# A change to a kernel

A Trainium2 kernel in raw Bass. Each change is traced through the code before it is run; then its result is given, and at the end why.

## The inputs

From the reference program:

~~~python
kernel_name = 'mk_adaln_attn_ffn_d1_seqx_r8_7aa033'
~~~

The reference program's inputs, by name, type and shape:

~~~text
x: float32 [4, 256, 128]
cond_1024: float32 [4, 128]
L0_cond_W_z: float32 [128, 128]
L0_cond_U_z: float32 [128, 128]
L0_cond_C_z: float32 [128, 128]
L0_cond_b_z: float32 [128]
L0_cond_W_r: float32 [128, 128]
L0_cond_U_r: float32 [128, 128]
L0_cond_C_r: float32 [128, 128]
L0_cond_b_r: float32 [128]
L0_cond_W: float32 [128, 128]
L0_cond_U: float32 [128, 128]
L0_cond_C: float32 [128, 128]
L0_cond_b: float32 [128]
L0_cond2_router_W: float32 [256, 8]
L0_cond2_router_bias: float32 [8]
L0_cond2_w1: float32 [128, 256]
L0_cond2_w3: float32 [128, 256]
L0_cond2_w2: float32 [256, 128]
L0_cond2_W1e: float32 [8, 128, 128]
L0_cond2_W2e: float32 [8, 128, 128]
L0_ffn_n1_w: float32 [128]
L0_ffn_n2_w: float32 [128]
L0_ffn_wq: float32 [128, 128]
L0_ffn_wk: float32 [128, 128]
L0_ffn_wv: float32 [128, 128]
L0_ffn_wo: float32 [128, 128]
L0_ffn_qn_w: float32 [8]
L0_ffn_kn_w: float32 [8]
L0_ffn_gate_w: float32 [4, 128]
L0_ffn_e0_up: float32 [256, 128]
L0_ffn_e0_down: float32 [128, 256]
L0_ffn_e1_w1: float32 [256, 128]
L0_ffn_e1_w2: float32 [256, 128]
L0_ffn_e1_down: float32 [128, 256]
L0_ffn_e2_l1: float32 [256, 128]
L0_ffn_e2_l2: float32 [256, 256]
L0_ffn_e2_l3: float32 [256, 256]
L0_ffn_e2_l4: float32 [128, 256]
L0_ffn_e3_down: float32 [128, 128]
L0_ffn_e3_up: float32 [256, 128]
L0_ffn_e3_out: float32 [128, 256]
~~~

## The kernel

This version passes the check below. Parts that the changes do not touch are left out, as marked.

~~~python
from contextlib import ExitStack
import concourse.bass as bass
from concourse import mybir
F32 = mybir.dt.float32
BF16 = mybir.dt.bfloat16
U32 = mybir.dt.uint32
ALU = mybir.AluOpType
ACT = mybir.ActivationFunctionType
X = mybir.AxisListType.X
P = 128
B, T, D = 4, 256, 128
TC = P // B
NC = T // TC
E1, E2 = 8, 4
HEADS, HD = 16, 8
G = 4
HG = HEADS // G
M_ZERO = 32
EPS = 1.1920929e-07
NEG = -1e30
FLT_MAX = 3.4028234663852886e38
REC = [("W_z", P), ("W_r", P), ("W", P), ("U_z", P), ("U_r", P), ("U", P), ("C_z", P), ("C_r", P), ("C", P)]
VEC = [("b_z", 1), ("b_r", 1), ("b", 1), ("n1", 1), ("n2", 1), ("cond", B), ("rbias", E1), ("qn", HD), ("kn", HD)]
CST = [("ident", P), ("inv", NC * TC), ("head_f", HEADS), ("head_p", HG), ("pick_t", TC), ("count8", 8),
       ("mask", (2 * NC - 1) * TC)]
MIX = [("rw_x", E1), ("rw_c", E1), ("w1", 2 * P), ("w3", 2 * P), ("w2", 2 * P), ("up", E1 * P), ("down", E1 * P)]
FFN = [("wq", P), ("wk", P), ("wv", P), ("wo", P),
# ... lines 28 to 31 left out
    at, found = 0, {}
# ... lines 33 to 36 left out
def build(nc, xT, rec, vec, cst, mix, ffn, out):
    with ExitStack() as ctx:
        def sb(name, *shape, dt=F32):
            return ctx.enter_context(nc.sbuf_tensor(name, [P, *shape], dt))
        def bank(name):
            return ctx.enter_context(nc.psum_tensor(name, [P, 512], F32))
        def sem(name):
            return ctx.enter_context(nc.semaphore(name))
# ... lines 45 to 49 left out
        def part(pack, name, lo=0, n=None):
            t, found = packs[pack]
            a, b = found[name]
            return t[:, a + lo:(b if n is None else a + lo + n)]
# ... lines 54 to 69 left out
        x1 = sb("x1", P)
        x1t = sb("x1t", P)
        sm = sb("sm", 64)
        ix1, ix2 = sb("ix1", 8, dt=U32), sb("ix2", 8, dt=U32)
        comb = sb("comb", E1)
        th_sh, s_a, s_h = sb("th_sh", 2, P), sb("s_a", 2, P), sb("s_h", 2, P)
        ge = sb("ge", E1, P)
        acc = sb("acc", P)
        x2 = sb("x2", P)
        sq = sb("sq", 2 * P)
        rs = sb("rs", 8)
        hn, hn_f = sb("hn", P), sb("hn_f", P)
        ss_h, r_h = sb("ss_h", 2 * HEADS), sb("r_h", 2 * HEADS)
        q_n, q_s, k_n = sb("q_n", P), sb("q_s", P), sb("k_n", P)
        v_n, k_f, q_f = sb("v_n", P), sb("k_f", P), sb("q_f", B, TC)
# ... lines 85 to 103 left out
        bk_r, bk_z, bk_h = bank("bk_r"), bank("bk_z"), bank("bk_h")
        b0, b1, b2, b3, b4 = (bank(f"b{i}") for i in range(5))
# ... lines 106 to 111 left out
        names = """r_acc z_acc h_acc r_act z_act h_act g_ready kept_ready new_ready h_ready run_ready left""".split()
        R = [{n: sem(f"{n}_{k}") for n in names} for k in ("even", "odd")]
        cleared = sem("cleared")
        names = """mean_ready x1_ready lg_ps nl_ready sig_e dchain dchain2 dchain3 e_ready comb_ready x1t_ps x1t_ready sh_ps sh_th sa_ready
            sh_ready up_ps ge_ready shd_ps dn_ps acc_ready x2_ready ms_ready r1_ready hn_ready hn_ps hnf_ready qk_ps v_ps
            sq_ready ssh_ready rh_ready qn_ready qs_ready kn_ready qt_ps kt_ps qm_ready qf_ready kf_ready vn_ready kc_ready vc_ready
            sc_ps nmax_ready pe_ready pt_ps pt_ready pv_ps inv_ready aom_ready ao_ps aof_ready wo_ps x3_ready
            ms2_ready r2_ready xn_ready xn_ps xnf_ready gt_ps ge_nl ge_e wts_ready hid_ps hid_ready e1_ps
            e1_th ea_ready eh_ready o_ps moe_ready base_ready x3c_ready fin_free parts_done""".split()
        S = {n: sem(n) for n in names}
# ... lines 122 to 126 left out
        def pacer(*programs):
            due = [next(p, None) for p in programs]
            def advance(step):
                for n, p in enumerate(programs):
                    while due[n] is not None and due[n] <= step:
                        due[n] = next(p, None)
            return advance
        def merge(*programs, after=None):
            advance = pacer(*programs)
            for t in range(2 * TC):
                advance((t + 1) / 2 - 0.25)
                advance((t + 1) / 2 - 0.05)
                if after:
                    after((t + 1) / 2)
        def earlier(program, steps):
            for step in program:
                yield step - steps
        LOOPS = ((2, 2 + NC // 2, NC // 2), (2 + NC // 2, NC, NC - 2))
        def begin(engine, name, go, n):
            engine.wait_ge(go, n)
            engine.sem_inc(begun[name], 1)
# ... lines 148 to 155 left out
        def chunks(engine, name, one_pass):
            def both(c, k, nk):
                begin(engine, name, cleared, c - 1)
                one_pass(c, R[k], R[1 - k], nk)
            one_pass(0, R[0], None, None)
            one_pass(1, R[1], R[0], None)
            for lo, hi, nk in LOOPS:
                with engine.Fori(lo, hi - 1, 2) as c:
                    both(c, 0, nk)
                    both(c + 1, 1, nk)
        ALL = 1e9
        WINDOW, WINDOW_BOTH, WINDOW_TAIL = 1000, 1300, 0
        def bcast(ap, axis, shape):
            return ap.unsqueeze(axis).to_broadcast(shape)
        def tile_cols(tile):
            return bass.ds(tile * P, P)
        @block.tensor
        def _(pe):
            streamed = [0]
            window = [WINDOW]
            def keep_clock(bk):
                while streamed[0] < window[0]:
                    n = min(3 * P, window[0] - streamed[0])
                    mm(bk[:, P:P + n], idle[:, 0:P], idle[:, 0:n], start=False)
                streamed[0] = 0
            def table_load():
                streamed[0] -= 3000
            def mm(o, w, r, start=True, stop=True):
                streamed[0] += o.free_size() * w.shape[0] * (4 if w.dtype == F32 else 1) // P
                return pe.matmul(o, w, r, start=start, stop=stop, skip_group_check=True)
            def transpose(o, x):
                streamed[0] += P
                return pe.transpose(o, x, ident)
# ... lines 189 to 191 left out
            def at(bk, t):
                return bk[:, t:P:TC]
            def gru(advance, c, R, before):
                streamed[0] = 0
                for t in range(TC):
                    if t == 0 and not before:
                        mm(at(bk_r, t), u_half[:, 1, :], h2[:, 0, :], start=False).then_inc(R["r_acc"], 1)
                    else:
                        last, n = (R, t) if t else (before, TC)
                        pe.wait_ge(last["kept_ready"], n)
                        mm(at(bk_r, t), u_half[:, 3, :], kept[:, t % 2, :], start=False)
                        advance(t - 0.4)
                        keep_clock(bk_r)
                        pe.wait_ge(last["new_ready"], n)
                        mm(at(bk_r, t), u_half[:, 1, :], new[:, t % 2, :], start=False).then_inc(R["r_acc"], 1)
                        pe.wait_ge(last["h_ready"], n)
                    mm(at(bk_z, t), u_half[:, 0, :], h2[:, t % 2, :], start=False).then_inc(R["z_acc"], 1)
                    if t == 0:
                        if before:
                            pe.wait_ge(before["h_act"], TC)
                        fill(2, bk_h, c)
                    enter(pe, "pe", t, c)
                    advance(t + 0.1 if t < TC - 1 else ALL)
                    leave(pe, t, before)
                    keep_clock(bk_h)
                    pe.wait_ge(R["g_ready"], t + 1)
                    mm(at(bk_h, t), u_half[:, 2, :], g_in[:, t % 2, :], start=False).then_inc(R["h_acc"], 1)
                pe.wait_ge(R["r_act"], TC)
                fill(1, bk_r, c + 1)
                pe.wait_ge(R["z_act"], TC)
                fill(0, bk_z, c + 1)
            def setup():
                yield 20.1
                pe.wait_ge(in_mix, 16)
                pe.wait_ge(cr_ready, 1)
                mm(b1[:, 0:E1], cond_rep[:, :, :], part("mix", "rw_c")).then_inc(rc_ps, 1)
            def part1(i):
                yield 0.6
                pe.wait_ge(S["x1_ready"], 1)
                mm(b0[:, 0:E1], x1[:, :], part("mix", "rw_x")).then_inc(S["lg_ps"], 1)
                transpose(b1[:, 0:P], x1[:, :]).then_inc(S["x1t_ps"], 1)
                for e in range(E1):
                    yield 1.1 + e / 2
                    if e < 2:
                        pe.wait_ge(S[("nl_ready", "x1t_ready")[e]], 1)
                    else:
                        pe.wait_ge(S["ge_ready"], e - 1)
                    mm((b0, b1)[e % 2][:, 0:P], part("mix", "up", e * P, P), x1[:, :]).then_inc(S["up_ps"], 1)
                for j, bk in enumerate((b0, b1)):
                    yield 5.1 + j
                    pe.wait_ge(S["ge_ready"], E1 - 1 + j)
                    mm(bk[:, 0:P], part("mix", "w1", j * P, P), x1[:, :])
                    yield 5.6 + j
                    mm(bk[:, P:2 * P], part("mix", "w3", j * P, P), x1[:, :]).then_inc(S["sh_ps"], 1)
                yield 7.6
                pe.wait_ge(S["sh_ready"], 2)
                mm(b0[:, 0:P], s_h[:, 0, :], part("mix", "w2", 0, P), stop=False)
                yield 8.1
                mm(b0[:, 0:P], s_h[:, 1, :], part("mix", "w2", P, P), start=False).then_inc(S["shd_ps"], 1)
                for e in range(E1):
                    yield 8.6 + e / 2
                    if e == 0:
                        pe.wait_ge(S["ge_ready"], E1)
                    else:
                        pe.wait_ge(S["acc_ready"], e)
                    mm((b1, b0)[e % 2][:, 0:P], ge[:, e, :], part("mix", "down", e * P, P)).then_inc(S["dn_ps"], 1)
                yield 14.6
                pe.wait_ge(S["hn_ready"], 1)
                transpose(b0[:, 0:P], hn[:, :]).then_inc(S["hn_ps"], 1)
                yield 15.1
                pe.wait_ge(S["hnf_ready"], 1)
                mm(b1[:, 0:P], hn_f[:, :], part("ffn", "wq"))
                mm(b1[:, P:2 * P], hn_f[:, :], part("ffn", "wk")).then_inc(S["qk_ps"], 1)
                yield 15.6
                mm(b0[:, 0:P], hn_f[:, :], part("ffn", "wv")).then_inc(S["v_ps"], 1)
                yield 20.6
                pe.wait_ge(S["vn_ready"], 1)
                pe.wait_ge(S["kn_ready"], 1)
                transpose(b0[:, 0:P], k_n[:, :]).then_inc(S["kt_ps"], 1)
                yield 21.1
                pe.wait_ge(S["qs_ready"], 1)
                transpose(b1[:, 0:P], q_s[:, :]).then_inc(S["qt_ps"], 1)
            def attention(i, nk, banks=(b2,)):
                keys = nk * TC
                ao = b4[:, :].rearrange("p (b g f) -> p b g f", b=B, g=G)
                rounds = (nk + 3) // 4
                def scores(m):
                    if m == 0:
                        pe.wait_ge(S["kc_ready"], 1)
# ... lines 281 to 304 left out
                              v_c[:, (c * G + g) * P:(c * G + g + 1) * P], start=(c == 0), stop=(c == nk - 1))
                    if c == nk - 1:
                        last.then_inc(S["pv_ps"], 1)
                lead = 1.5 * (len(banks) - 1)
                pieces = [(4.6 + 1.5 * m - lead, scores, (m,)) for m in range(2 * G)]
                for g in range(G):
                    at = 7.6 + 3 * g
                    pieces += [(at + (1.0, 2.0, 2.5, 3.0)[c // 2], values, (g, c)) for c in range(nk)]
                    pieces += [(at + (0.5, 2.0)[n], turn, (g, n)) for n in range(rounds)]
                if lead == 0:
                    pieces.append((5.6, table_load, ()))
                for at, piece, args in sorted(pieces, key=lambda p: p[0]):
                    yield round(at, 1)
                    piece(*args)
# ... lines 319 to 335 left out
                def f(name, k=0):
                    return part("ffn", name, k * P, P)
# ... lines 338 to 405 left out
            chunks(pe, "pe", one_pass)
            def busy(*levels):
                def after(step):
                    window[0] = [n for start, n in levels if step > start][-1]
                    keep_clock(bk_h)
                return after
            begin(pe, "pe", parts_go, NC)
            merge(part1(NC - 1), attention(NC - 2, NC, (b2, bk_z)), after=busy((0, 0)))
            pe.drain().then_inc(S["parts_done"], 1)
            streamed[0] = -8500
            keep_clock(bk_h)
            begin(pe, "pe", parts_go, NC + 1)
            merge(earlier(mixture((b0, b1, bk_r), apart=True), 23), attention(NC - 1, NC, (b2, bk_z)), after=busy((0, 0)))
            pe.drain().then_inc(S["parts_done"], 1)
            begin(pe, "pe", parts_go, NC + 2)
            merge(earlier(mixture(apart=True), 23), after=busy((0, 0)))
        @block.scalar
        def _(act):
            def at(bk, t):
                return bk[:, t:P:TC]
            def gru(advance, c, R, before):
                for t in range(TC):
                    act.wait_ge(R["r_acc"], t + 1)
                    act.activation(tr[:, t % 2, :], at(bk_r, t), ACT.Tanh, scale=0.5).then_inc(R["r_act"], 1)
                    act.wait_ge(R["z_acc"], t + 1)
                    act.activation(tz[:, t % 2, :], at(bk_z, t), ACT.Tanh, scale=0.5).then_inc(R["z_act"], 1)
                    enter(act, "act", t, c)
                    advance(t + 0.3 if t < TC - 1 else ALL)
                    leave(act, t, before)
                    act.wait_ge(R["h_acc"], t + 1)
                    act.activation(th[:, t % 2, :], at(bk_h, t), ACT.Tanh).then_inc(R["h_act"], 1)
                    if t < TC - 1:
                        advance(t + 0.7)
            def part1(i):
                yield 1.3
                act.wait_ge(S["base_ready"], 1)
                act.wait_ge(S["x1t_ps"], 1)
                act.copy(x1t[:, :], b1[:, 0:P]).then_inc(S["x1t_ready"], 1)
                for e in range(E1):
                    yield 1.3 + e // 2 + 0.4 * (e % 2)
                    act.wait_ge(S["up_ps"], e + 1)
                    act.activation(ge[:, e, :], (b0, b1)[e % 2][:, 0:P], ACT.Gelu).then_inc(S["ge_ready"], 1)
                for j, bk in enumerate((b0, b1)):
                    yield 5.7 + j
                    act.wait_ge(S["sh_ps"], j + 1)
                    act.activation(th_sh[:, j, :], bk[:, 0:P], ACT.Tanh, scale=0.5).then_inc(S["sh_th"], 1)
                yield 14.7
                act.wait_ge(S["hn_ps"], 1)
                act.copy(hn_f[:, :], b0[:, 0:P]).then_inc(S["hnf_ready"], 1)
                yield 15.7
                act.wait_ge(S["qk_ps"], 1)
                act.activation(sq[:, :], b1[:, 0:2 * P], ACT.Square).then_inc(S["sq_ready"], 1)
                yield 16.3
                act.wait_ge(S["v_ps"], 1)
                act.copy(v_n[:, :], b0[:, 0:P]).then_inc(S["vn_ready"], 1)
                yield 20.7
                act.wait_ge(S["kt_ps"], 1)
                act.copy(k_f[:, :], b0[:, 0:P]).then_inc(S["kf_ready"], 1)
                yield 21.3
                act.wait_ge(S["qt_ps"], 1)
                act.copy(q_f[:, :, :], b1[:, 0:P].rearrange("p (b t) -> p b t", b=B)).then_inc(S["qf_ready"], 1)
            def attention(i, nk, banks=(b2,)):
                keys = nk * TC
                rounds = (nk + 3) // 4
                yield 0.7
                act.copy(k_c[:, tile_cols(i)], k_f[:, :]).then_inc(S["kc_ready"], 1)
                def cache_v(b):
                    rows = slice(TC * b, TC * (b + 1))
                    act.copy(v_c[rows, bass.ds(i * (G * P), G * P)].rearrange("p (g b f) -> p g b f", g=G, b=B)[:, :, b, :],
                             v_n[rows, :].rearrange("p (g f) -> p g f", g=G)).then_inc(S["vc_ready"], 1)
                def exps(n):
                    g, b = n // B, n % B
                    act.wait_ge(S["nmax_ready"], n // 2 + 1)
                    if b == 0 and g >= 2:
                        act.wait_ge(S["pt_ps"], (g - 1) * rounds)
                    o = p_e[:, g % 2, :].rearrange("p (c b t) -> p c b t", b=B, t=TC)[:, 0:nk, b, :]
                    cols = slice((n % 2) * keys, (n % 2 + 1) * keys)
                    act.activation(o, banks[n // 2 % len(banks)][:, cols].rearrange("p (c t) -> p c t", t=TC), ACT.Exp,
                                   bias=nmax[:, n:n + 1],
                                   accum_out=psum_r[:, b * G + g:b * G + g + 1]).then_inc(S["pe_ready"], 1)
                def spread(g, n, m):
                    act.wait_ge(S["pt_ps"], g * rounds + n + 1)
                    if g >= 2 and n == 0 and m == 0:
                        act.wait_ge(S["pv_ps"], g - 1)
                    if 4 * n + 2 * m < nk:
                        lo = n * 512 + m * 256
                        act.copy(p_t[:, g % 2, lo:lo + 256], b3[:, m * 256:m * 256 + 256]).then_inc(S["pt_ready"], 1)
                for g in range(G + 1):
                    at = 5.3 + 3 * g
                    yield at
                    if g < G:
                        exps(4 * g)
                    if g:
                        spread(g - 1, 0, 0)
                    yield at + 0.4
                    if g < G:
                        exps(4 * g + 1)
                    if g == 0:
                        yield at + 0.7
                        cache_v(0)
                        cache_v(1)
                    else:
                        spread(g - 1, 0, 1)
                    if g < G:
                        yield at + 1.4
                        exps(4 * g + 2)
                    if g and rounds == 2:
                        yield at + 1.4
                        spread(g - 1, 1, 0)
                    if g < G:
                        yield at + 2.0
                        exps(4 * g + 3)
                    if g == 0:
                        yield at + 2.4
                        cache_v(2)
                        cache_v(3)
                    if g and rounds == 2:
                        yield at + 2.0
                        spread(g - 1, 1, 1)
                yield 21.3
                act.wait_ge(S["ao_ps"], 1)
                act.copy(ao_f[:, :], b2[:, 0:P]).then_inc(S["aof_ready"], 1)
            def mixture(banks=(b2, b3, b4), apart=False):
                ba, bb, bc = banks
                yield 23.7
                act.wait_ge(S["xn_ps"], 1)
                act.copy(xn_f[:, :], ba[:, 0:P]).then_inc(S["xnf_ready"], 1)
                def gelu(n):
                    act.wait_ge(S["hid_ps"], n + 1)
                    act.activation(gf[:, n, :], (ba, bb)[n % 2][:, 0:P], ACT.Gelu).then_inc(S["hid_ready"], 1)
                def tanh(j):
                    act.wait_ge(S["e1_ps"], j + 1)
                    act.activation(th_e[:, j, :], bc[:, 0:P], ACT.Tanh, scale=0.5).then_inc(S["e1_th"], 1)
                yield 24.3
                gelu(0)
                yield 24.7
                gelu(1)
                gelu(2)
                yield 25.3
                gelu(3)
                tanh(0)
                yield 25.7
                gelu(4)
                yield 26.3
                gelu(5)
                tanh(1)
                yield 26.7
                gelu(6)
                yield 27.3
                gelu(7)
                gelu(8)
                yield 27.7
                gelu(9)
                yield 28.3
                gelu(10)
# ... lines 561 to 565 left out
                    gru(pacer(part1(0)) if before else pacer(), c, R, before)
            chunks(act, "act", one_pass)
            begin(act, "act", parts_go, NC)
            merge(part1(NC - 1), attention(NC - 2, NC, (b2, bk_z)))
            act.drain().then_inc(S["parts_done"], 1)
            begin(act, "act", parts_go, NC + 1)
            merge(earlier(mixture((b0, b1, bk_r), apart=True), 23), attention(NC - 1, NC, (b2, bk_z)))
            act.drain().then_inc(S["parts_done"], 1)
            begin(act, "act", parts_go, NC + 2)
            merge(earlier(mixture(apart=True), 23))
        @block.vector
        def _(dve):
            def gru(advance, c, R, before):
                def add_run(t):
                    dve.wait_ge(R["h_ready"], t + 1)
                    if t >= 1:
                        dve.wait_ge(R["run_ready"], t)
                    prev = (t - 1) % TC
                    dve.tensor_tensor(run[:, :, t], run[:, :, prev], h2[:, (t + 1) % 2, :],
                                      ALU.add).then_inc(R["run_ready"], 1)
                for t in range(TC):
                    h, nxt = h2[:, t % 2, :], (t + 1) % 2
                    dve.wait_ge(R["r_act"], t + 1)
                    if t >= 1:
                        dve.wait_ge(R["h_ready"], t)
                    elif before:
                        dve.wait_ge(before["h_ready"], TC)
                    dve.scalar_tensor_tensor(g_in[:, t % 2, :], tr[:, t % 2, :], 1.0, h, ALU.add,
                                             ALU.mult).then_inc(R["g_ready"], 1)
                    enter(dve, "dve", t, c)
                    advance(t + 0.2)
                    if t >= 1:
                        add_run(t - 1)
                    dve.wait_ge(R["z_act"], t + 1)
                    dve.scalar_tensor_tensor(kept[:, nxt, :], tz[:, t % 2, :], 1.0, h, ALU.subtract,
                                             ALU.mult).then_inc(R["kept_ready"], 1)
                    advance(t + 0.4 if t < TC - 1 else ALL)
                    leave(dve, t, before)
                    dve.wait_ge(R["h_act"], t + 1)
                    dve.scalar_tensor_tensor(new[:, nxt, :], tz[:, t % 2, :], 1.0, th[:, t % 2, :], ALU.add,
                                             ALU.mult).then_inc(R["new_ready"], 1)
                    dve.wait_ge(R["new_ready"], t + 1)
                    dve.scalar_tensor_tensor(h2[:, nxt, :], kept[:, nxt, :], -0.5, new[:, nxt, :], ALU.mult,
                                             ALU.add).then_inc(R["h_ready"], 1)
                    if t < TC - 1:
                        advance(t + 0.8)
                add_run(TC - 1)
            def chained(name):
                count = [0]
                def step(ins):
                    count[0] += 1
                    ins.then_inc(S[name], 1)
                def after():
                    dve.wait_ge(S[name], count[0])
                return step, after
            count8 = part("cst", "count8")
            def setup():
                yield 15.8
                dve.wait_ge(in_ffn, 16)
                for lo, hi, w in (("wq", "wv", "n1"), ("gate", "e3_down", "n2")):
                    t, found = packs["ffn"]
                    cols = t[:, found[lo][0]:found[hi][1]]
                    dve.tensor_scalar(cols, cols, part("vec", w), None, ALU.mult).then_inc(dve_setup, 1)
                    yield 17.8
                yield 21.4
                dve.wait_ge(rc_ps, 1)
                dve.tensor_copy(route_c[:, :], b1[:, 0:E1]).then_inc(dve_setup, 1)
            def part1(i, last_run, alone=False):
# ... lines 634 to 641 left out
                yield 0.4
                dve.wait_ge(S["mean_ready"], 1)
                dve.tensor_tensor(x1[:, :], mean[:, :, :].rearrange("p b t -> p (b t)"), x_sb[:, tile_cols(i)],
                                  ALU.add).then_inc(S["x1_ready"], 1)
                nl, e1, s, sel, mx, first, mask, q = (sm[:, 8 * k:8 * k + 8] for k in range(8))
                yield 0.8
                dve.wait_ge(S["lg_ps"], 1)
                dve.scalar_tensor_tensor(nl, b0[:, 0:E1], -1.0, route_c[:, :], ALU.mult,
                                         ALU.subtract).then_inc(S["nl_ready"], 1)
                def swiglu(j, bk):
                    yield 5.8 + j
                    dve.wait_ge(S["sh_th"], j + 1)
                    dve.scalar_tensor_tensor(s_a[:, j, :], th_sh[:, j, :], 1.0, bk[:, 0:P], ALU.add,
                                             ALU.mult).then_inc(S["sa_ready"], 1)
                    yield 6.2 + j
                    dve.wait_ge(S["sa_ready"], j + 1)
                    dve.tensor_tensor(s_h[:, j, :], s_a[:, j, :], bk[:, P:2 * P], ALU.mult).then_inc(S["sh_ready"], 1)
                yield 3.2
                dve.wait_ge(S["sig_e"], 1)
                step(dve.tensor_scalar(e1, e1, 1.0, None, ALU.add))
                yield 3.4
# ... lines 663 to 680 left out
                after()
                den, ok = q[:, 0:1], q[:, 1:2]
                step(dve.scalar_tensor_tensor(sel, mask, 1.0, s, ALU.mult, ALU.mult, accum_out=den))
                yield from swiglu(0, b0)
                yield 6.2
                after()
                step(dve.tensor_scalar(ok, den, 1e-9, None, ALU.is_gt))
                step(dve.tensor_scalar(q[:, 2:3], den, 1e-9, None, ALU.add))
                yield 6.4
                after()
                step(dve.reciprocal(q[:, 3:4], q[:, 2:3]))
                step(dve.tensor_scalar(q[:, 4:5], ok, -0.5, 0.5, ALU.mult, ALU.add))
                yield from swiglu(1, b1)
                after()
                step(dve.tensor_tensor(q[:, 5:6], q[:, 3:4], ok, ALU.mult))
                yield 7.4
                step(dve.tensor_scalar(first, mask, q[:, 4:5], None, ALU.mult))
                yield 7.8
                after()
                dve.scalar_tensor_tensor(comb[:, :], sel, q[:, 5:6], first, ALU.mult,
                                         ALU.add).then_inc(S["comb_ready"], 1)
                yield 8.4
                dve.wait_ge(S["shd_ps"], 1)
                dve.tensor_scalar(acc[:, :], b0[:, 0:P], 0.5, None, ALU.mult).then_inc(S["acc_ready"], 1)
                dve.wait_ge(S["comb_ready"], 1)
                for e in range(E1):
                    yield 8.8 + e / 2
                    dve.wait_ge(S["dn_ps"], e + 1)
                    dve.wait_ge(S["acc_ready"], e + 1)
                    dve.scalar_tensor_tensor(acc[:, :], (b1, b0)[e % 2][:, 0:P], comb[:, e:e + 1], acc[:, :], ALU.mult,
                                             ALU.add).then_inc(S["acc_ready"], 1)
                yield 12.8
                dve.wait_ge(S["acc_ready"], E1 + 1)
                dve.wait_ge(S["base_ready"], 1)
                dve.tensor_scalar(x2[:, :], acc[:, :], 1.0 / 3.0, None, ALU.mult).then_inc(S["x2_ready"], 1)
                yield 13.2
                dve.wait_ge(S["x2_ready"], 1)
# ... lines 718 to 721 left out
                dve.tensor_scalar(rs[:, 1:2], rs[:, 0:1], 1.0 / D, EPS, ALU.mult, ALU.add).then_inc(S["ms_ready"], 1)
                yield 14.2
                dve.wait_ge(S["r1_ready"], 1)
                dve.tensor_scalar(hn[:, :], x2[:, :], rs[:, 2:3], None, ALU.mult).then_inc(S["hn_ready"], 1)
# ... lines 726 to 729 left out
                after()
                dve.tensor_scalar(ss_h[:, :], ss_h[:, :], 1.0 / HD, EPS, ALU.mult, ALU.add).then_inc(S["ssh_ready"], 1)
                def heads(ap):
                    return ap.rearrange("p (h d) -> p h d", d=HD)
                yield 19.8
                dve.wait_ge(S["rh_ready"], 1)
                dve.tensor_tensor(heads(k_n[:, :]), heads(b1[:, P:2 * P]), bcast(r_h[:, HEADS:], 2, [P, HEADS, HD]),
                                  ALU.mult).then_inc(S["kn_ready"], 1)
                yield 20.2
                dve.tensor_tensor(heads(q_n[:, :]), heads(b1[:, 0:P]), bcast(r_h[:, 0:HEADS], 2, [P, HEADS, HD]),
                                  ALU.mult).then_inc(S["qn_ready"], 1)
                yield 20.8
                dve.wait_ge(S["qn_ready"], 1)
                dve.tensor_tensor(q_s[:, :], q_n[:, :], qk_scale[:, :], ALU.mult).then_inc(S["qs_ready"], 1)
            def attention(i, nk, banks=(b2,), late=False):
                step, after = chained("dchain2")
                keys = nk * TC
                def take_over(at):
                    yield at[0]
                    dve.tensor_copy(x3[:, :], x2[:, :]).then_inc(S["x3c_ready"], 1)
                    yield at[1]
                    dve.tensor_tensor(base[:, :], x2[:, :], x1t[:, :], ALU.add).then_inc(S["base_ready"], 1)
                if not late:
                    yield from take_over((0.8, 1.2))
                for m in range(2 * G):
                    yield 4.8 + 1.5 * m + (0.1 if m % 2 else 0.0)
                    dve.wait_ge(S["sc_ps"], m + 1)
                    dve.tensor_reduce(nmax[:, 2 * m:2 * m + 2], banks[m % len(banks)][:, 0:2 * keys].rearrange("p (n k) -> p n k", n=2),
                                      X, ALU.max, negate=True).then_inc(S["nmax_ready"], 1)
                yield 17.2
                dve.wait_ge(S["pe_ready"], B * G)
                dve.reciprocal(inv_sum[:, :], psum_r[:, :]).then_inc(S["inv_ready"], 1)
                if late:
                    yield from take_over((18.2, 18.4))
                for h in range(HG):
                    yield (19.8, 20.2, 20.4, 20.8)[h]
                    dve.wait_ge(S["inv_ready"], 1)
                    dve.wait_ge(S["pv_ps"], G)
                    o = ao_m[:, :, :, h * HD:(h + 1) * HD].rearrange("p b g d -> p (b g) d")
                    s_ = b4[:, :].rearrange("p (n f) -> p n f", f=32)[:, :, h * HD:(h + 1) * HD]
                    dve.scalar_tensor_tensor(o, s_, part("cst", "head_p", h, 1), bcast(inv_sum[:, :], 2, [P, 16, HD]),
                                             ALU.mult, ALU.mult).then_inc(S["aom_ready"], 1)
                yield 21.8
                dve.wait_ge(S["wo_ps"], 1)
                dve.wait_ge(S["x3c_ready"], 1)
                dve.tensor_tensor(x3[:, M_ZERO:], x3[:, M_ZERO:], b3[:, M_ZERO:P], ALU.add).then_inc(S["x3_ready"], 1)
                dve.wait_ge(S["base_ready"], 1)
                dve.tensor_tensor(base[:, M_ZERO:], base[:, M_ZERO:], b3[:, M_ZERO:P], ALU.add).then_inc(S["base_ready"], 1)
                yield 22.2
                dve.wait_ge(S["x3_ready"], 1)
                step(dve.scalar_tensor_tensor(sq2[:, :], x3[:, :], 1.0, x3[:, :], ALU.mult, ALU.mult,
                                              accum_out=rs2[:, 3:4]))
                yield 22.4
                after()
                dve.tensor_scalar(rs2[:, 4:5], rs2[:, 3:4], 1.0 / D, EPS, ALU.mult, ALU.add).then_inc(S["ms2_ready"], 1)
                yield 23.4
                dve.wait_ge(S["r2_ready"], 1)
                dve.tensor_scalar(xn[:, :], x3[:, :], rs2[:, 5:6], None, ALU.mult).then_inc(S["xn_ready"], 1)
# ... lines 788 to 790 left out
                def swiglu(j, at):
                    yield at[0]
                    dve.wait_ge(S["e1_th"], j + 1)
                    dve.scalar_tensor_tensor(e_a[:, j, :], th_e[:, j, :], 1.0, bc[:, 0:P], ALU.add,
                                             ALU.mult).then_inc(S["ea_ready"], 1)
                    yield at[1]
                    dve.wait_ge(S["ea_ready"], j + 1)
                    dve.tensor_tensor(e_h[:, j, :], e_a[:, j, :], bc[:, P:2 * P], ALU.mult).then_inc(S["eh_ready"], 1)
# ... lines 799 to 883 left out
                    gru(pacer(part1(0, before, alone=True) if before else setup()), c, R, before)
            chunks(dve, "dve", one_pass)
            begin(dve, "dve", parts_go, NC)
            merge(part1(NC - 1, R[1]), attention(NC - 2, NC, (b2, bk_z)))
            dve.drain().then_inc(S["parts_done"], 1)
            begin(dve, "dve", parts_go, NC + 1)
            merge(earlier(mixture((b0, b1, bk_r), apart=True), 23), attention(NC - 1, NC, (b2, bk_z), late=True))
            dve.drain().then_inc(S["parts_done"], 1)
            begin(dve, "dve", parts_go, NC + 2)
            merge(earlier(mixture(apart=True), 23))
# ... lines 894 to 902 left out
                pool.tensor_tensor(sm[:, 8:16], e_const[:, :], sm[:, 0:8], ALU.pow).then_inc(S["sig_e"], 1)
            def part1():
                pool.wait_ge(S["ms_ready"], 1)
                pool.tensor_tensor(rs[:, 2:3], rs[:, 1:2], neg_half[:, 0:1], ALU.pow).then_inc(S["r1_ready"], 1)
                pool.wait_ge(S["ssh_ready"], 1)
                pool.tensor_tensor(r_h[:, :], ss_h[:, :], neg_half[:, :], ALU.pow).then_inc(S["rh_ready"], 1)
# ... lines 909 to 996 left out
def kernel(**inputs):
# ... lines 998 to 1002 left out
    def rows(w):
        return np.concatenate(np.split(w, w.shape[0] // P, axis=0), axis=1)
    def square(w):
        return np.concatenate([w[k * P:(k + 1) * P, j * P:(j + 1) * P] for j in range(2) for k in range(2)], axis=1)
# ... lines 1007 to 1012 left out
    mix = [a[m + "router_W"][:P], a[m + "router_W"][P:], a[m + "w1"], a[m + "w3"], rows(a[m + "w2"]),
           *a[m + "W1e"], *a[m + "W2e"]]
    ffn = [a[f + "wq"].T, a[f + "wk"].T, a[f + "wv"].T, a[f + "wo"].T,
           a[f + "gate_w"].T, a[f + "e0_up"].T, a[f + "e1_w1"].T, a[f + "e1_w2"].T, a[f + "e2_l1"].T, a[f + "e3_down"].T,
           rows(a[f + "e0_down"].T), rows(a[f + "e1_down"].T), square(a[f + "e2_l2"].T), square(a[f + "e2_l3"].T),
           rows(a[f + "e2_l4"].T), a[f + "e3_up"].T, rows(a[f + "e3_out"].T)]
# ... lines 1019 to 1023 left out
    aps = [nc.dram_tensor(n, v.shape, mb.dt.float32, kind="ExternalInput").ap() for n, v in arrays.items()]
    out = nc.dram_tensor("out", (NC, P, D), mb.dt.float32, kind="ExternalOutput").ap()
# ... lines 1026 to 1029 left out
~~~

## The check

Each version is built for the chip and then run in the instruction-level simulator with its race detector on. The run must end, and the outputs must be finite and agree with the reference within bounds. A version can fail by a data race, a semaphore race, a deadlock, NaN or inf, wrong values, a read of memory that it has not written, or a refusal by the build. The simulator fills memory that was never written with NaN and refuses most reads of bytes that still belong to an earlier tile.

## Change 1, to the kernel above

~~~diff
--- before.py
+++ after.py
@@ -112,8 +112,8 @@
         names = """r_acc z_acc h_acc r_act z_act h_act g_ready kept_ready new_ready h_ready run_ready left""".split()
         R = [{n: sem(f"{n}_{k}") for n in names} for k in ("even", "odd")]
         cleared = sem("cleared")
-        names = """mean_ready x1_ready lg_ps nl_ready sig_e dchain dchain2 dchain3 e_ready comb_ready x1t_ps x1t_ready sh_ps sh_th sa_ready
-            sh_ready up_ps ge_ready shd_ps dn_ps acc_ready x2_ready ms_ready r1_ready hn_ready hn_ps hnf_ready qk_ps v_ps
+        names = """mean_ready x1_ready nl_ready sig_e dchain dchain2 dchain3 e_ready comb_ready x1t_ps x1t_ready sh_ps sh_th sa_ready
+            sh_ready up_ps ge_ready shd_ps dn_ps acc_ready x2_ready ms_ready r1_ready hn_ready hn_ps hnf_ready qkv_ps
             sq_ready ssh_ready rh_ready qn_ready qs_ready kn_ready qt_ps kt_ps qm_ready qf_ready kf_ready vn_ready kc_ready vc_ready
             sc_ps nmax_ready pe_ready pt_ps pt_ready pv_ps inv_ready aom_ready ao_ps aof_ready wo_ps x3_ready
             ms2_ready r2_ready xn_ready xn_ps xnf_ready gt_ps ge_nl ge_e wts_ready hid_ps hid_ready e1_ps
@@ -141,6 +141,7 @@
         def earlier(program, steps):
             for step in program:
                 yield step - steps
+        SCORES = (b2, b1)
         LOOPS = ((2, 2 + NC // 2, NC // 2), (2 + NC // 2, NC, NC - 2))
         def begin(engine, name, go, n):
             engine.wait_ge(go, n)
@@ -228,50 +229,47 @@
             def part1(i):
                 yield 0.6
                 pe.wait_ge(S["x1_ready"], 1)
-                mm(b0[:, 0:E1], x1[:, :], part("mix", "rw_x")).then_inc(S["lg_ps"], 1)
-                transpose(b1[:, 0:P], x1[:, :]).then_inc(S["x1t_ps"], 1)
+                mm(b0[:, 0:E1], x1[:, :], part("mix", "rw_x"))
+                transpose(b0[:, P:2 * P], x1[:, :]).then_inc(S["x1t_ps"], 1)
                 for e in range(E1):
-                    yield 1.1 + e / 2
-                    if e < 2:
-                        pe.wait_ge(S[("nl_ready", "x1t_ready")[e]], 1)
+                    yield 1.6 + e / 2
+                    if e == 0:
+                        pe.wait_ge(S["nl_ready"], 1)
+                        pe.wait_ge(S["x1t_ready"], 1)
                     else:
-                        pe.wait_ge(S["ge_ready"], e - 1)
-                    mm((b0, b1)[e % 2][:, 0:P], part("mix", "up", e * P, P), x1[:, :]).then_inc(S["up_ps"], 1)
-                for j, bk in enumerate((b0, b1)):
-                    yield 5.1 + j
-                    pe.wait_ge(S["ge_ready"], E1 - 1 + j)
-                    mm(bk[:, 0:P], part("mix", "w1", j * P, P), x1[:, :])
-                    yield 5.6 + j
-                    mm(bk[:, P:2 * P], part("mix", "w3", j * P, P), x1[:, :]).then_inc(S["sh_ps"], 1)
-                yield 7.6
+                        pe.wait_ge(S["ge_ready"], e)
+                    mm(b0[:, 0:P], part("mix", "up", e * P, P), x1[:, :]).then_inc(S["up_ps"], 1)
+                for j in range(2):
+                    yield (5.6, 7.1)[j]
+                    pe.wait_ge(S[("ge_ready", "sh_ready")[j]], (E1, 1)[j])
+                    mm(b0[:, 0:P], part("mix", "w1", j * P, P), x1[:, :])
+                    mm(b0[:, P:2 * P], part("mix", "w3", j * P, P), x1[:, :]).then_inc(S["sh_ps"], 1)
+                yield 8.1
                 pe.wait_ge(S["sh_ready"], 2)
                 mm(b0[:, 0:P], s_h[:, 0, :], part("mix", "w2", 0, P), stop=False)
-                yield 8.1
                 mm(b0[:, 0:P], s_h[:, 1, :], part("mix", "w2", P, P), start=False).then_inc(S["shd_ps"], 1)
                 for e in range(E1):
                     yield 8.6 + e / 2
-                    if e == 0:
-                        pe.wait_ge(S["ge_ready"], E1)
-                    else:
-                        pe.wait_ge(S["acc_ready"], e)
-                    mm((b1, b0)[e % 2][:, 0:P], ge[:, e, :], part("mix", "down", e * P, P)).then_inc(S["dn_ps"], 1)
+                    pe.wait_ge(S["acc_ready"], e + 1)
+                    mm(b0[:, 0:P], ge[:, e, :], part("mix", "down", e * P, P)).then_inc(S["dn_ps"], 1)
                 yield 14.6
                 pe.wait_ge(S["hn_ready"], 1)
                 transpose(b0[:, 0:P], hn[:, :]).then_inc(S["hn_ps"], 1)
                 yield 15.1
                 pe.wait_ge(S["hnf_ready"], 1)
-                mm(b1[:, 0:P], hn_f[:, :], part("ffn", "wq"))
-                mm(b1[:, P:2 * P], hn_f[:, :], part("ffn", "wk")).then_inc(S["qk_ps"], 1)
-                yield 15.6
-                mm(b0[:, 0:P], hn_f[:, :], part("ffn", "wv")).then_inc(S["v_ps"], 1)
+                mm(b0[:, 0:P], hn_f[:, :], part("ffn", "wv"))
+                mm(b0[:, P:2 * P], hn_f[:, :], part("ffn", "wq"))
+                mm(b0[:, 2 * P:3 * P], hn_f[:, :], part("ffn", "wk")).then_inc(S["qkv_ps"], 1)
                 yield 20.6
                 pe.wait_ge(S["vn_ready"], 1)
                 pe.wait_ge(S["kn_ready"], 1)
+                pe.wait_ge(S["qn_ready"], 1)
                 transpose(b0[:, 0:P], k_n[:, :]).then_inc(S["kt_ps"], 1)
                 yield 21.1
                 pe.wait_ge(S["qs_ready"], 1)
-                transpose(b1[:, 0:P], q_s[:, :]).then_inc(S["qt_ps"], 1)
-            def attention(i, nk, banks=(b2,)):
+                pe.wait_ge(S["kf_ready"], 1)
+                transpose(b0[:, P:2 * P], q_s[:, :]).then_inc(S["qt_ps"], 1)
+            def attention(i, nk, banks=SCORES):
                 keys = nk * TC
                 ao = b4[:, :].rearrange("p (b g f) -> p b g f", b=B, g=G)
                 rounds = (nk + 3) // 4
@@ -305,14 +303,12 @@
                               v_c[:, (c * G + g) * P:(c * G + g + 1) * P], start=(c == 0), stop=(c == nk - 1))
                     if c == nk - 1:
                         last.then_inc(S["pv_ps"], 1)
-                lead = 1.5 * (len(banks) - 1)
-                pieces = [(4.6 + 1.5 * m - lead, scores, (m,)) for m in range(2 * G)]
+                pieces = [(6.1, table_load, ())]
                 for g in range(G):
-                    at = 7.6 + 3 * g
-                    pieces += [(at + (1.0, 2.0, 2.5, 3.0)[c // 2], values, (g, c)) for c in range(nk)]
-                    pieces += [(at + (0.5, 2.0)[n], turn, (g, n)) for n in range(rounds)]
-                if lead == 0:
-                    pieces.append((5.6, table_load, ()))
+                    at = 4.6 + 3 * g
+                    pieces += [(at, scores, (2 * g,)), (at + 1.0, scores, (2 * g + 1,))]
+                    pieces += [(at + (3.5, 4.5, 5.0, 5.5)[c // 2], values, (g, c)) for c in range(nk)]
+                    pieces += [(at + (2.5, 4.5)[n], turn, (g, n)) for n in range(rounds)]
                 for at, piece, args in sorted(pieces, key=lambda p: p[0]):
                     yield round(at, 1)
                     piece(*args)
@@ -410,12 +406,12 @@
                     keep_clock(bk_h)
                 return after
             begin(pe, "pe", parts_go, NC)
-            merge(part1(NC - 1), attention(NC - 2, NC, (b2, bk_z)), after=busy((0, 0)))
+            merge(part1(NC - 1), attention(NC - 2, NC), after=busy((0, 0)))
             pe.drain().then_inc(S["parts_done"], 1)
             streamed[0] = -8500
             keep_clock(bk_h)
             begin(pe, "pe", parts_go, NC + 1)
-            merge(earlier(mixture((b0, b1, bk_r), apart=True), 23), attention(NC - 1, NC, (b2, bk_z)), after=busy((0, 0)))
+            merge(earlier(mixture((b0, bk_z, bk_r), apart=True), 23), attention(NC - 1, NC), after=busy((0, 0)))
             pe.drain().then_inc(S["parts_done"], 1)
             begin(pe, "pe", parts_go, NC + 2)
             merge(earlier(mixture(apart=True), 23), after=busy((0, 0)))
@@ -440,31 +436,31 @@
                 yield 1.3
                 act.wait_ge(S["base_ready"], 1)
                 act.wait_ge(S["x1t_ps"], 1)
-                act.copy(x1t[:, :], b1[:, 0:P]).then_inc(S["x1t_ready"], 1)
+                act.copy(x1t[:, :], b0[:, P:2 * P]).then_inc(S["x1t_ready"], 1)
                 for e in range(E1):
-                    yield 1.3 + e // 2 + 0.4 * (e % 2)
+                    yield 1.7 + (e + 1) // 2 - 0.4 * (e % 2)
                     act.wait_ge(S["up_ps"], e + 1)
-                    act.activation(ge[:, e, :], (b0, b1)[e % 2][:, 0:P], ACT.Gelu).then_inc(S["ge_ready"], 1)
-                for j, bk in enumerate((b0, b1)):
-                    yield 5.7 + j
+                    act.activation(ge[:, e, :], b0[:, 0:P], ACT.Gelu).then_inc(S["ge_ready"], 1)
+                for j in range(2):
+                    yield 6.3 + j
                     act.wait_ge(S["sh_ps"], j + 1)
-                    act.activation(th_sh[:, j, :], bk[:, 0:P], ACT.Tanh, scale=0.5).then_inc(S["sh_th"], 1)
+                    act.activation(th_sh[:, j, :], b0[:, 0:P], ACT.Tanh, scale=0.5).then_inc(S["sh_th"], 1)
                 yield 14.7
                 act.wait_ge(S["hn_ps"], 1)
                 act.copy(hn_f[:, :], b0[:, 0:P]).then_inc(S["hnf_ready"], 1)
                 yield 15.7
-                act.wait_ge(S["qk_ps"], 1)
-                act.activation(sq[:, :], b1[:, 0:2 * P], ACT.Square).then_inc(S["sq_ready"], 1)
+                act.wait_ge(S["qkv_ps"], 1)
+                act.activation(sq[:, :], b0[:, P:3 * P], ACT.Square).then_inc(S["sq_ready"], 1)
                 yield 16.3
-                act.wait_ge(S["v_ps"], 1)
+                act.wait_ge(S["qkv_ps"], 1)
                 act.copy(v_n[:, :], b0[:, 0:P]).then_inc(S["vn_ready"], 1)
                 yield 20.7
                 act.wait_ge(S["kt_ps"], 1)
                 act.copy(k_f[:, :], b0[:, 0:P]).then_inc(S["kf_ready"], 1)
                 yield 21.3
                 act.wait_ge(S["qt_ps"], 1)
-                act.copy(q_f[:, :, :], b1[:, 0:P].rearrange("p (b t) -> p b t", b=B)).then_inc(S["qf_ready"], 1)
-            def attention(i, nk, banks=(b2,)):
+                act.copy(q_f[:, :, :], b0[:, P:2 * P].rearrange("p (b t) -> p b t", b=B)).then_inc(S["qf_ready"], 1)
+            def attention(i, nk, banks=SCORES):
                 keys = nk * TC
                 rounds = (nk + 3) // 4
                 yield 0.7
@@ -490,38 +486,14 @@
                     if 4 * n + 2 * m < nk:
                         lo = n * 512 + m * 256
                         act.copy(p_t[:, g % 2, lo:lo + 256], b3[:, m * 256:m * 256 + 256]).then_inc(S["pt_ready"], 1)
-                for g in range(G + 1):
-                    at = 5.3 + 3 * g
-                    yield at
-                    if g < G:
-                        exps(4 * g)
-                    if g:
-                        spread(g - 1, 0, 0)
-                    yield at + 0.4
-                    if g < G:
-                        exps(4 * g + 1)
-                    if g == 0:
-                        yield at + 0.7
-                        cache_v(0)
-                        cache_v(1)
-                    else:
-                        spread(g - 1, 0, 1)
-                    if g < G:
-                        yield at + 1.4
-                        exps(4 * g + 2)
-                    if g and rounds == 2:
-                        yield at + 1.4
-                        spread(g - 1, 1, 0)
-                    if g < G:
-                        yield at + 2.0
-                        exps(4 * g + 3)
-                    if g == 0:
-                        yield at + 2.4
-                        cache_v(2)
-                        cache_v(3)
-                    if g and rounds == 2:
-                        yield at + 2.0
-                        spread(g - 1, 1, 1)
+                pieces = [(1.7 + b, cache_v, (b,)) for b in range(B)]
+                for g in range(G):
+                    at = 5.7 + 3 * g
+                    pieces += [(at + k // 2, exps, (4 * g + k,)) for k in range(4)]
+                    pieces += [(at + (2.0, 2.0, 3.6, 4.0)[m], spread, (g, m // 2, m % 2)) for m in range(2 * rounds)]
+                for at, piece, args in sorted(pieces, key=lambda p: p[0]):
+                    yield round(at, 1)
+                    piece(*args)
                 yield 21.3
                 act.wait_ge(S["ao_ps"], 1)
                 act.copy(ao_f[:, :], b2[:, 0:P]).then_inc(S["aof_ready"], 1)
@@ -566,10 +538,10 @@
                     gru(pacer(part1(0)) if before else pacer(), c, R, before)
             chunks(act, "act", one_pass)
             begin(act, "act", parts_go, NC)
-            merge(part1(NC - 1), attention(NC - 2, NC, (b2, bk_z)))
+            merge(part1(NC - 1), attention(NC - 2, NC))
             act.drain().then_inc(S["parts_done"], 1)
             begin(act, "act", parts_go, NC + 1)
-            merge(earlier(mixture((b0, b1, bk_r), apart=True), 23), attention(NC - 1, NC, (b2, bk_z)))
+            merge(earlier(mixture((b0, bk_z, bk_r), apart=True), 23), attention(NC - 1, NC))
             act.drain().then_inc(S["parts_done"], 1)
             begin(act, "act", parts_go, NC + 2)
             merge(earlier(mixture(apart=True), 23))
@@ -645,15 +617,15 @@
                                   ALU.add).then_inc(S["x1_ready"], 1)
                 nl, e1, s, sel, mx, first, mask, q = (sm[:, 8 * k:8 * k + 8] for k in range(8))
                 yield 0.8
-                dve.wait_ge(S["lg_ps"], 1)
+                dve.wait_ge(S["x1t_ps"], 1)
                 dve.scalar_tensor_tensor(nl, b0[:, 0:E1], -1.0, route_c[:, :], ALU.mult,
                                          ALU.subtract).then_inc(S["nl_ready"], 1)
                 def swiglu(j, bk):
-                    yield 5.8 + j
+                    yield 6.4 + j
                     dve.wait_ge(S["sh_th"], j + 1)
                     dve.scalar_tensor_tensor(s_a[:, j, :], th_sh[:, j, :], 1.0, bk[:, 0:P], ALU.add,
                                              ALU.mult).then_inc(S["sa_ready"], 1)
-                    yield 6.2 + j
+                    yield 6.8 + j
                     dve.wait_ge(S["sa_ready"], j + 1)
                     dve.tensor_tensor(s_h[:, j, :], s_a[:, j, :], bk[:, P:2 * P], ALU.mult).then_inc(S["sh_ready"], 1)
                 yield 3.2
@@ -681,21 +653,20 @@
                 after()
                 den, ok = q[:, 0:1], q[:, 1:2]
                 step(dve.scalar_tensor_tensor(sel, mask, 1.0, s, ALU.mult, ALU.mult, accum_out=den))
-                yield from swiglu(0, b0)
-                yield 6.2
+                yield 5.8
                 after()
                 step(dve.tensor_scalar(ok, den, 1e-9, None, ALU.is_gt))
                 step(dve.tensor_scalar(q[:, 2:3], den, 1e-9, None, ALU.add))
-                yield 6.4
+                yield 6.2
                 after()
                 step(dve.reciprocal(q[:, 3:4], q[:, 2:3]))
                 step(dve.tensor_scalar(q[:, 4:5], ok, -0.5, 0.5, ALU.mult, ALU.add))
-                yield from swiglu(1, b1)
+                yield from swiglu(0, b0)
                 after()
                 step(dve.tensor_tensor(q[:, 5:6], q[:, 3:4], ok, ALU.mult))
-                yield 7.4
+                yield 7.2
                 step(dve.tensor_scalar(first, mask, q[:, 4:5], None, ALU.mult))
-                yield 7.8
+                yield from swiglu(1, b0)
                 after()
                 dve.scalar_tensor_tensor(comb[:, :], sel, q[:, 5:6], first, ALU.mult,
                                          ALU.add).then_inc(S["comb_ready"], 1)
@@ -707,7 +678,7 @@
                     yield 8.8 + e / 2
                     dve.wait_ge(S["dn_ps"], e + 1)
                     dve.wait_ge(S["acc_ready"], e + 1)
-                    dve.scalar_tensor_tensor(acc[:, :], (b1, b0)[e % 2][:, 0:P], comb[:, e:e + 1], acc[:, :], ALU.mult,
+                    dve.scalar_tensor_tensor(acc[:, :], b0[:, 0:P], comb[:, e:e + 1], acc[:, :], ALU.mult,
                                              ALU.add).then_inc(S["acc_ready"], 1)
                 yield 12.8
                 dve.wait_ge(S["acc_ready"], E1 + 1)
@@ -733,15 +704,15 @@
                     return ap.rearrange("p (h d) -> p h d", d=HD)
                 yield 19.8
                 dve.wait_ge(S["rh_ready"], 1)
-                dve.tensor_tensor(heads(k_n[:, :]), heads(b1[:, P:2 * P]), bcast(r_h[:, HEADS:], 2, [P, HEADS, HD]),
+                dve.tensor_tensor(heads(k_n[:, :]), heads(b0[:, 2 * P:3 * P]), bcast(r_h[:, HEADS:], 2, [P, HEADS, HD]),
                                   ALU.mult).then_inc(S["kn_ready"], 1)
                 yield 20.2
-                dve.tensor_tensor(heads(q_n[:, :]), heads(b1[:, 0:P]), bcast(r_h[:, 0:HEADS], 2, [P, HEADS, HD]),
+                dve.tensor_tensor(heads(q_n[:, :]), heads(b0[:, P:2 * P]), bcast(r_h[:, 0:HEADS], 2, [P, HEADS, HD]),
                                   ALU.mult).then_inc(S["qn_ready"], 1)
                 yield 20.8
                 dve.wait_ge(S["qn_ready"], 1)
                 dve.tensor_tensor(q_s[:, :], q_n[:, :], qk_scale[:, :], ALU.mult).then_inc(S["qs_ready"], 1)
-            def attention(i, nk, banks=(b2,), late=False):
+            def attention(i, nk, banks=SCORES, late=False):
                 step, after = chained("dchain2")
                 keys = nk * TC
                 def take_over(at):
@@ -752,7 +723,7 @@
                 if not late:
                     yield from take_over((0.8, 1.2))
                 for m in range(2 * G):
-                    yield 4.8 + 1.5 * m + (0.1 if m % 2 else 0.0)
+                    yield 4.8 + 3 * (m // 2) + m % 2
                     dve.wait_ge(S["sc_ps"], m + 1)
                     dve.tensor_reduce(nmax[:, 2 * m:2 * m + 2], banks[m % len(banks)][:, 0:2 * keys].rearrange("p (n k) -> p n k", n=2),
                                       X, ALU.max, negate=True).then_inc(S["nmax_ready"], 1)
@@ -884,10 +855,10 @@
                     gru(pacer(part1(0, before, alone=True) if before else setup()), c, R, before)
             chunks(dve, "dve", one_pass)
             begin(dve, "dve", parts_go, NC)
-            merge(part1(NC - 1, R[1]), attention(NC - 2, NC, (b2, bk_z)))
+            merge(part1(NC - 1, R[1]), attention(NC - 2, NC))
             dve.drain().then_inc(S["parts_done"], 1)
             begin(dve, "dve", parts_go, NC + 1)
-            merge(earlier(mixture((b0, b1, bk_r), apart=True), 23), attention(NC - 1, NC, (b2, bk_z), late=True))
+            merge(earlier(mixture((b0, bk_z, bk_r), apart=True), 23), attention(NC - 1, NC, late=True))
             dve.drain().then_inc(S["parts_done"], 1)
             begin(dve, "dve", parts_go, NC + 2)
             merge(earlier(mixture(apart=True), 23))
~~~

### Trace

1. The hunks in order.
- Semaphores: `lg_ps`, `qk_ps`, `v_ps` go, `qkv_ps` comes.
- `SCORES = (b2, b1)` becomes the default `banks` of all three `attention` programs.
- PE `part1`: every output moves into `b0` (logits `0:E1`, x1 transpose `P:2P`, up, w1, down `0:P`, w3 `P:2P`, v/q/k `0:3P`, k transpose `0:P`, q transpose `P:2P`); waits and steps change.
- PE `attention`: new steps, `table_load` at 6.1 always.
- PE, ACT, DVE tails: `attention` uses `SCORES`; `mixture` uses `(b0, bk_z, bk_r)`.
- ACT `part1`: reads move to `b0`, waits on `qkv_ps`.
- ACT `attention`: sorted pieces, `cache_v` at 1.7 to 4.7.
- DVE `part1`: `nl` waits on `x1t_ps`, both `swiglu` on `b0`, reads move to `b0`.
- DVE `attention`: reduce steps `4.8 + 3 * (m // 2) + m % 2`.

2. The rule for banks. The Trainium skill, page "PSUM — Partial Sum Buffer", states that two different engines on one bank and quadrant at once collide, read against read included, and also at disjoint columns. Each `bank` is `[P, 512]` F32, one 2 KiB bank over all four quadrants, so any two engines in `b0` need a semaphore between them.

3. The start of `part1`. PE writes `b0[:, 0:E1]`, then `transpose(b0[:, P:2 * P], x1[:, :]).then_inc(S["x1t_ps"], 1)`. Does one increment cover both? The same page states that matmuls start and complete in program order, so `x1t_ps` = 1 covers the logits too. The loss of `lg_ps` costs nothing here.

4. The two readers after `x1t_ps`.
- DVE, step 0.8: `dve.wait_ge(S["x1t_ps"], 1)`, then `scalar_tensor_tensor(nl, b0[:, 0:E1], ...)`, increments `nl_ready`.
- ACT, step 1.3: `act.wait_ge(S["base_ready"], 1)`, `act.wait_ge(S["x1t_ps"], 1)`, then `act.copy(x1t[:, :], b0[:, P:2 * P])`, increments `x1t_ready`.
Before the change these read `b0` and `b1`; now both read `b0`. Is ACT's copy ordered after the `nl` read? ACT never waits on `nl_ready`, and DVE never waits on `x1t_ready`. The only candidate is `base_ready`.

5. Who gives `base_ready` its first count? In DVE `attention`, `take_over((0.8, 1.2))` issues `tensor_tensor(base, x2, x1t).then_inc(S["base_ready"], 1)` at step 1.2. In `merge(part1(NC - 1, R[1]), attention(NC - 2, NC))`, `advance(0.95)` emits `nl` (0.8) and the `x3` copy (0.8), and `advance(1.25)` emits the `base` add. The same page calls the VectorE queue strict FIFO, so the `base` add is issued two instructions behind the `nl` read. That is issue order, and the Trainium skill does not say that the completion of a later DVE instruction implies that an earlier one's PSUM read has ended. No wait on `nl_ready` stands between them, so the order is likely in those passes but is not made by a semaphore on the `nl` instruction.

6. The passes with `part1` alone. ACT has `gru(pacer(part1(0)) if before else pacer(), c, R, before)` and DVE has `part1(0, before, alone=True)`. No `attention` runs, yet ACT still waits for `base_ready` 1, so the increment comes from elsewhere. Lines 634 to 641 and `one_pass` are left out. The printed part of DVE `part1` holds no increment of `base_ready` after the `nl` line, only `dve.wait_ge(S["base_ready"], 1)` at 12.8. So no printed line places that increment after the `nl` read in this pass.

7. Does the recurrence order them? On ACT at `t = 1` the copy (1.3) is emitted by `advance(t + 0.3)` after the waits `r_acc` 2 and `z_acc` 2. PE increments those after `kept_ready` 1, `new_ready` 1 and `h_ready` 1. On DVE the `nl` read (0.8) is emitted by `advance(t + 0.8)` at `t = 0`, after the instruction that increments `h_ready`. The chain reaches DVE only before `nl`. The next DVE signal, `g_ready` 2, reaches ACT through `h_acc` 2, which ACT awaits after the copy. ACT's copy and DVE's read of `b0` are therefore free to overlap in chunk 1: a read-against-read conflict in one bank.

8. Up, shared and down matmuls.
- e = 0 waits on `nl_ready` and `x1t_ready`, so both readers have left. e = 1 waits on `ge_ready` 1, e = 7 on `ge_ready` 7: each overwrite follows the Gelu of the one before.
- j = 0 waits on `ge_ready` 8. ACT's Tanh waits on `sh_ps` 1, DVE's `s_a` on `sh_th` 1, `s_h` on `sa_ready` 1. j = 1 waits on `sh_ready` 1, w2 on `sh_ready` 2.
- Down e = 0 waits on `acc_ready` 1 (the `0.5` scale), e = 7 on `acc_ready` 8. DVE reaches 9 = `E1 + 1`.
These form one chain with one engine in `b0` at a time. The steps also run producer first: up e = 1 at PE 2.1, Gelu at 1.7 + 1 − 0.4 = 2.3; up e = 7 at 5.1, Gelu at 5.3; w1 j = 1 at PE 7.1, after `s_h` j = 0 at DVE 6.8.

9. q, k, v in `b0`. PE waits on `hnf_ready` before writing `0:3P` (384 of 512 columns). ACT reads `P:3P` at 15.7 (`sq_ready`) and `0:P` at 16.3 (`vn_ready`). DVE reads `2P:3P` at 19.8 after `rh_ready` alone, which follows `ssh_ready` and so `sq_ready` at best; lines 726 to 729 are left out. Nothing printed makes DVE wait on `vn_ready`. Inside `gru` the recurrence semaphores between steps 16 and 19 may carry the order; in the tail `merge` only `pe_ready` 16 at DVE 17.2 is near, and its last `exps` is at 14.7 + 1 = 15.7, before the `v_n` copy. This is a second unordered ACT and DVE pair in `b0`, met later. PE's k transpose waits on `vn_ready`, `kn_ready`, `qn_ready`, and the q transpose on `kf_ready`, which closes the PE side.

10. `cache_v` now runs from 1.7. It reads `v_n`, written by ACT at 16.3 of the earlier pass and rewritten at 16.3 of this one; its reader `values` is left out.

11. Scores alternate `b2` (m even) and `b1` (m odd). `part1` no longer touches `b1`, and the tail `mixture` takes `bk_z` in its place. `setup` uses `b1[:, 0:E1]` in chunk 0 only. Waits in `scores` and `turn` are left out. For g = 0: scores at PE 4.6 and 5.6, reduces at DVE 4.8 and 5.8, `exps` at ACT 5.7, 5.7, 6.7, 6.7, `turn` at 7.1, `spread` at 7.7, `values` from 8.1. No printed wait precedes its producer, so no cycle shows.

12. Weighing. Shapes and operands stay legal and the counts agree. The first fault is the pair of steps 4 to 7, ACT's `x1t` copy and DVE's `nl` read of `b0` in the first pass that runs `part1`; the `v_n` and `k_n` pair of step 9 comes second. The forecast is a PSUM bank conflict reported as a data race.

Verdict before the run: it fails with a data race (chance of passing: 35 in 100).

### Result

The version failed with a data race.

~~~text
PsumBankConflict: PSUM bank conflict (core 0): Activation READ(b0) and the earlier DVE READ(b0) both use PSUM bank 3, partitions 0-31, and nothing orders them: the earlier instruction is DVE instruction #187 and engine Activation is only synchronized with DVE instructions through #186.
Prior Instruction I-6633 : DVE TensorScalarPtr wait:S[x1t_ps]>=1 out=[dt.float32@sm_set:[[64, 128], [1, 8]]] in=[dt.float32@b0_set:[[512, 128], [1, 8]], -1, dt.float32@route_c_set:[[8, 128], [1, 8]]] op0=AluOpType.mult reverse0=False op1=AluOpType.subtract reverse1=False apply_transpose=False is_tensor_scalar_addr=False is_scalar_tensor_tensor=True is_tensor_tensor_scan=False negate_second_output=False  update:S[nl_ready]++1
Current Instruction I-4365 : ACT TensorCopy wait:S[x1t_ps]>=1 out=[dt.float32@x1t_set:[[128, 128], [1, 128]]] in=[dt.float32@b0_set+128:[[512, 128], [1, 128]]]  update:S[x1t_ready]++1
~~~

## Trying a fix

Steps 4 to 7 found this pair: DVE I-6633, instruction #187, reads `b0` for `nl`; ACT I-4365 reads it for `x1t`, synchronized through #186 only. ACT must wait for `nl_ready`. Step 9's `v_n` and `k_n` pair is the same slip in the tail; DVE must wait for `vn_ready`.

~~~diff
--- before.py
+++ after.py
@@ -437,4 +437,5 @@
                 act.wait_ge(S["base_ready"], 1)
                 act.wait_ge(S["x1t_ps"], 1)
+                act.wait_ge(S["nl_ready"], 1)
                 act.copy(x1t[:, :], b0[:, P:2 * P]).then_inc(S["x1t_ready"], 1)
                 for e in range(E1):
@@ -705,4 +706,5 @@
                 yield 19.8
                 dve.wait_ge(S["rh_ready"], 1)
+                dve.wait_ge(S["vn_ready"], 1)
                 dve.tensor_tensor(heads(k_n[:, :]), heads(b0[:, 2 * P:3 * P]), bcast(r_h[:, HEADS:], 2, [P, HEADS, HD]),
                                   ALU.mult).then_inc(S["kn_ready"], 1)
~~~

Both pairs of readers become ordered. Neither wait closes a cycle: `nl` needs only `x1t_ps` and earlier work, and the `v_n` copy needs only `qkv_ps` and earlier work. Each semaphore reaches 1 once per pass and is already awaited at 1 by PE, so no count changes. What remains is the left-out code: waits in `scores`, `values` and `turn` under the two-bank scores and the early `cache_v`, and how the shared semaphores are cleared. That leaves a moderate risk. Chance of passing: 80 in 100.

The patched version passed the check.

The pass confirms that the two waits together clear the reported conflict; no chip ran the patched version. The first wait cures the fault and gives up only an overlap that one bank forbids. The `vn_ready` wait was not tested alone, and the text before the patch states the tail pair as certain although step 9 rested partly on left-out lines 726 to 729. In the `gru` passes that wait likely adds order already there.

## Why change 1 failed

The rule comes from the Trainium skill, page "PSUM — Partial Sum Buffer": two engines on one bank and quadrant at once collide, read against read and at disjoint columns too. Before the change ACT copied from `b1[:, 0:P]` while DVE read `b0[:, 0:E1]`, so separate banks protected the pair. A chip would be harmed if the reads overlap: that page reports status 1004 and wrong data for colliding readers.

The trace in hindsight. Steps 4 and 7 decided it. Step 6 rested on left-out lines for the source of `base_ready`; the message settles that this wait does not reach the `nl` read. It names no chunk, so "chunk 1" of step 7 is likely, not shown. The doubt of step 5 about passes with `attention` stays open. The suspected fault of step 9 rested partly on left-out lines and was not run alone; in the patched version DVE waits on `vn_ready`, which orders that pair. Steps 10 and 11 also rested on left-out lines; the patched version passed with those parts of the change in place.

To carry over. When outputs from two PSUM banks are packed into one, list every ScalarE and VectorE access to that bank and check that each pair on different engines in one quadrant is ordered, directly or through a chain of semaphores, not only each access against the matmul. One producer count that releases two engines does not by itself order them, and disjoint columns do not help.
